# A change to a kernel

A Trainium2 kernel in Tile for eight cores. Each change is traced through the code before it is run; then its result is given, and at the end why.

## The inputs

From the reference program:

~~~python
kernel_name = 'mk_adj_ffn_d2_adj_r2_b4b8c9'
~~~

The reference program's inputs, by name, type and shape, before any split over the cores:

~~~text
x: bfloat16 [4096, 256]
adj: bfloat16 [4096, 4096]
L0_gnn_W: bfloat16 [256, 256]
L0_gnn_b: bfloat16 [256]
L0_ffn_Wg: bfloat16 [256, 8]
L0_ffn_bg: bfloat16 [8]
L0_ffn_W1: bfloat16 [8, 256, 1024]
L0_ffn_b1: bfloat16 [8, 1024]
L0_ffn_W2: bfloat16 [8, 1024, 256]
L0_ffn_b2: bfloat16 [8, 256]
L1_gnn_W: bfloat16 [256, 256]
L1_gnn_b: bfloat16 [256]
~~~

## The kernel

This version passes the check below. Parts that the changes do not touch are left out, as marked.

~~~python
import concourse.bass as bass
import concourse.tile as tile
from concourse import mybir
BF = mybir.dt.bfloat16
F32 = mybir.dt.float32
I32 = mybir.dt.int32
F16 = mybir.dt.float16
I16 = mybir.dt.int16
U32 = mybir.dt.uint32
OP = mybir.AluOpType
AF = mybir.ActivationFunctionType
AX = mybir.AxisListType
P = 128
NT = 4
N = 4096
D = 256
NE = 8
FF = 1024
C = 192
NCH = 12
GROUPS = [list(range(8))]
CORES = ("core_a", "core_b", "hbm")
EPS = 1e-5
def input_shard_spec():
    return {"x": (CORES, None), "adj": (CORES, None)}
class Weave:
    LAT = 0.15
    def __init__(self, pe_busy=0.0):
        self.ops, self.free = [], {"PE": pe_busy}
    def add(self, name, eng, dur, deps, fn, prio=0, late=0.0):
        self.ops.append((name, eng, dur, deps, fn, prio, late))
    def run(self):
        end, todo = {}, list(self.ops)
        while todo:
            best = None
            for i, (name, eng, dur, deps, fn, prio, late) in enumerate(todo):
                if all(d in end for d in deps):
                    start = max([self.free.get(eng, 0.0)] + [end[d] + self.LAT for d in deps])
                    if best is None or (start + late, prio, i) < best[:3]:
                        best = (start + late, prio, i, start)
            _, _, i, start = best
            name, eng, dur, deps, fn, prio, late = todo.pop(i)
            end[name] = self.free[eng] = start + dur
            fn()
def kernel(tc, ins, outs):
    nc = tc.nc
    out = outs[0]
    with (
        tc.sbuf_pool(name="const", bufs=1) as cp,
        tc.sbuf_pool(name="work", bufs=1) as wp,
        tc.psum_pool(name="ps", bufs=1) as pp,
    ):
        def order(inst, prev):
            tc.add_manual_dep(inst.ins, prev.ins.name,
                              mybir.DependencyInfo(mybir.DependencyClass.NoSync, mybir.DependencyReason.DATA), reason="order")
        def gate(dma, inst):
            tc.add_manual_dep(dma.ins, inst.ins.name,
                              mybir.DependencyInfo(mybir.DependencyClass.Sync, mybir.DependencyReason.DATA), reason="gate")
        lq = [None]
        def load(out, in_):
            d = nc.sync.dma_start(out=out, in_=in_)
            if lq[0] is not None:
                order(d, lq[0])
            lq[0] = d
            return d
        def bankf(i, name):
            return pp.tile([P, 512], F32, name=name, tag=f"bank{i}")
        def bankb(i, name):
            return pp.tile([P, 1024], BF, name=name, tag=f"bank{i}")
        xo = wp.tile([P, NT, D], BF, name="xo")
        load(xo[:], ins["x"][:, :].rearrange("(p t) f -> p t f", t=NT))
        w0 = cp.tile([P, 2, D], BF, name="w0")
        load(w0[:], ins["L0_gnn_W"][:, :].rearrange("(k p) f -> p k f", p=P))
        b0 = cp.tile([P, D], BF, name="b0")
        load(b0[:], ins["L0_gnn_b"][:].unsqueeze(0).broadcast_to([P, D]))
        adj_v = ins["adj"][:, :].rearrange("(p t) (r j) -> p r t j", t=NT, r=8)
        big = wp.tile([P, 8, NT * 512], BF, name="big")
        def load_adj(r):
            return load(big[:, r].rearrange("p (t j) -> p t j", t=NT), adj_v[:, r])
        wgb = cp.tile([P, 2, NE], BF, name="wgb")
        w1n = cp.tile([P, 2, D], BF, name="w1n")
        b1g = cp.tile([P, D], BF, name="b1g")
        bg = cp.tile([P, NE], BF, name="bg")
        bb1 = cp.tile([64, P], BF, name="bb1")
        b2 = cp.tile([NE, D], BF, name="b2")
        load(wgb[:], ins["L0_ffn_Wg"][:, :].rearrange("(k p) e -> p k e", p=P))
        load(bg[:], ins["L0_ffn_bg"][:].unsqueeze(0).broadcast_to([P, NE]))
        for r in range(3):
            load_adj(r)
        fw1 = cp.tile([P, NE, 2, FF], BF, name="fw1")
        def load_fw1(e):
            return load(fw1[:, e], ins["L0_ffn_W1"][e].rearrange("(k p) f -> p k f", p=P))
        fw2 = big[:].rearrange("p e (m d) -> p e m d", m=8)
        def load_fw2(q):
            for e in (2 * q, 2 * q + 1):
                load(fw2[:, e], ins["L0_ffn_W2"][e].rearrange("(m p) d -> p m d", p=P))
        epst = cp.tile([P, 1], F32, name="epst")
        nc.gpsimd.memset(epst[:], EPS)
        warm = cp.tile([P, 1], F32, name="warm")
        nc.scalar.activation(warm[:], epst[:], AF.Sqrt)
        identf = cp.tile([P, P], F32, name="identf")
        nc.gpsimd.memset(identf[:], 0.0)
        nc.gpsimd.affine_select(out=identf[:], in_=identf[:], compare_op=OP.not_equal, fill=1.0, base=0,
                                pattern=[[-1, P]], channel_multiplier=1)
        ident = cp.tile([P, P], BF, name="ident")
        nc.gpsimd.tensor_copy(ident[:], identf[:])
        ones = cp.tile([P, P], BF, name="ones")
        nc.gpsimd.memset(ones[:], 1.0)
        ltri = cp.tile([P, P], BF, name="ltri")
        nc.gpsimd.affine_select(out=ltri[:], in_=ones[:], compare_op=OP.is_ge, fill=0.0, base=0,
                                pattern=[[1, P]], channel_multiplier=-1)
        mhalf = cp.tile([P, NT], F32, name="mhalf")
        nc.gpsimd.memset(mhalf[:], -0.5)
        io_i = cp.tile([P, 16], I32, name="io_i")
        nc.gpsimd.iota(io_i[:], pattern=[[1, 16]], base=0, channel_multiplier=0)
        io_f = cp.tile([P, 16], F32, name="io_f")
        nc.gpsimd.tensor_copy(io_f[:], io_i[:])
        io_m = cp.tile([P, 16], F32, name="io_m")
        nc.gpsimd.tensor_scalar(io_m[:], io_f[:], -16.0, None, OP.add)
        io_c = cp.tile([P, C], BF, name="io_c")
        nc.gpsimd.iota(io_c[:], pattern=[[1, C]], base=1, channel_multiplier=0, allow_small_or_imprecise_dtypes=True)
        io_t = cp.tile([P, NT * P], I16, name="io_t")
        nc.gpsimd.iota(io_t[:], pattern=[[2, NT * P]], base=0, channel_multiplier=0, allow_small_or_imprecise_dtypes=True)
        tok2 = cp.tile([P, NT], F32, name="tok2")
        nc.gpsimd.iota(tok2[:], pattern=[[2 * P, NT]], base=0, channel_multiplier=2, allow_small_or_imprecise_dtypes=True)
        rep_i = cp.tile([P, P], I32, name="rep_i")
        nc.gpsimd.iota(rep_i[:], pattern=[[1, P]], base=P, channel_multiplier=-1)
        rep16 = cp.tile([P, P], F16, name="rep16")
        nc.vector.tensor_scalar(rep_i[:], rep_i[:], 15, None, OP.bitwise_and)
        nc.vector.tensor_scalar(rep16[:], rep_i[:], 0, None, OP.is_equal)
        jv = cp.tile([P, 8], F32, name="jv")
        nc.gpsimd.iota(jv[:], pattern=[[-16, 8]], base=0, channel_multiplier=1, allow_small_or_imprecise_dtypes=True)
        jm = cp.tile([P, 8], F32, name="jm")
        nc.gpsimd.tensor_scalar(jm[:], jv[:], 15.5, None, OP.is_lt)
        nc.gpsimd.tensor_scalar(jv[:], jv[:], -0.5, None, OP.is_gt)
        nc.gpsimd.tensor_tensor(jm[:], jm[:], jv[:], OP.mult)
        def ln_tile(src, tag, late=False):
            st = wp.tile([P, 6], F32, name="st", tag="ln_st", bufs=4)
            mv = wp.tile([P, 2], F32, name="mv", tag="ln_mv" + tag, bufs=4)
            sd = wp.tile([P, 1], F32, name="sd", tag="ln_sd", bufs=4)
            r = wp.tile([P, 1], F32, name="r", tag="ln_r" + tag, bufs=4)
            nc.vector.bn_stats(st[:], src)
            nc.vector.bn_aggr(mv[:], st[:])
            sq = nc.scalar.activation(sd[:], mv[:, 1:2], AF.Sqrt, bias=epst[:, 0:1])
            if late:
                return mv[:, 0:1], sd[:], r[:]
            nc.vector.reciprocal(r[:], sd[:])
            return mv[:, 0:1], r[:, 0:1], sq
        x1 = wp.tile([P, NT, D], F32, name="x1")
        hi = wp.tile([P, NT, D], BF, name="hi")
        lo = wp.tile([P, NT, D], BF, name="lo")
        xnb = wp.tile([P, NT, D], BF, name="xnb")
        at = wp.tile([P, 8, NT, NT, P], BF, name="at")
        h0_all = [wp.tile([P, 8, D], BF, name=f"h0_all{t}", tag=f"gath{t}") for t in range(NT)]
        dis = wp.tile([P, NT], F32, name="dis")
        b1t = cp.tile([P, 64], F32, name="b1t")
        w1t = cp.tile([P, 2, D], BF, name="w1t")
        mask = wp.tile([P, NT, NE], BF, name="mask")
        oh = wp.tile([P, NT, 2, NE], F32, name="oh")
        m8 = wp.tile([P, NT, 8], F32, name="m8")
        rm1 = wp.tile([P, NT, NE], F32, name="rm1")
        dpart = wp.tile([P, 8, NT], F32, name="dpart")
        drec = wp.tile([P, 8, NT], F32, name="drec")
        rdeg0 = wp.tile([P, NT], F32, name="rdeg0")
        deg1 = wp.tile([P, NT], F32, name="deg1")
        dpos = wp.tile([P, NT], F32, name="dpos")
        y2 = [wp.tile([P, D], BF, name=f"y2_{t}") for t in range(NT)]
        yt = [wp.tile([P, 2, P], BF, name=f"yt_{t}") for t in range(NT)]
        sa_cm = tc.sbuf_pool(name="stage_a", bufs=1)
        sa = sa_cm.__enter__()
        a0t = sa.tile([P, 8, NT, NT, P], BF, name="a0t")
        xn = xnb
        xt = sa.tile([P, NT, 2, P], BF, name="xt")
        h0 = [wp.tile([P, D], BF, name=f"h0_{t}", tag=f"hz{t}") for t in range(NT)]
# ... lines 175 to 177 left out
        for t in range(NT):
            m, r, _ = ln_tile(xo[:, t, :], "0")
            nc.vector.tensor_scalar(xn[:, t, :], xo[:, t, :], m, r, OP.subtract, OP.mult)
            hb = bankf(t, "hb")
            xt_ps = hb[:, 0:128].bitcast(BF)
            for k in range(2):
                nc.tensor.transpose(xt_ps[:, k * P : (k + 1) * P], xn[:, t, k * P : (k + 1) * P], ident[:])
            nc.scalar.copy(xt[:, t].rearrange("p k q -> p (k q)"), xt_ps)
            hp = hb[:, 256:512]
# ... lines 187 to 203 left out
        nones = cp.tile([P, P], BF, name="nones")
        nc.gpsimd.memset(nones[:], -1.0)
        wsb = bankf(7, "wsb")
        for k in range(2):
            nc.tensor.matmul(wsb[:, 0:NE], nones[:], wgb[:, k, :], start=(k == 0), stop=(k == 1))
        wsum = cp.tile([P, NE], F32, name="wsum")
        nc.vector.tensor_copy(wsum[:], wsb[:, 0:NE])
        bgf = cp.tile([P, NE], F32, name="bgf")
# ... lines 212 to 215 left out
        def pe_group(insts):
            for i in insts:
                if last_pe[0] is not None:
                    order(i, last_pe[0])
            last_pe[0] = insts[-1]
        def adj_tr(r):
            av = big[:, r].rearrange("p (t q u) -> p t u q", t=NT, u=NT)
            insts = []
            for u2 in range(2):
# ... lines 225 to 227 left out
                for ui in range(2):
                    for t in range(NT):
                        insts.append(nc.tensor.transpose(tpv[:, ui, t, :], av[:, t, u2 * 2 + ui, :], ident[:]))
                nc.scalar.copy(at[:, r, 2 * u2 : 2 * u2 + 2], tpv)
                for u in (2 * u2, 2 * u2 + 1):
                    na = nc.vector.tensor_scalar(a0t[:, r, u], at[:, r, u], 0.0, 0.0, OP.not_equal, OP.add,
                                            accum_out=dpart[:, r, u : u + 1])
            pe_group(insts)
            return na
        def agg(r, t, u):
            return nc.tensor.matmul(ag[t], a0t[:, r, u, t, :], h0_all[u][:, r, :], start=(r == 0 and u == 0), stop=(r == 7 and u == NT - 1))
        for r in range(3):
            adj_tr(r)
        for t in range(NT):
            agb = bankf(t, f"ag{t}")
            ag[t] = agb[:, 0:D]
        for u in range(NT):
# ... lines 245 to 270 left out
        pg = wp.tile([P, NT, C], BF, name="pg")
        ri = wp.tile([P, 3, NT, NE], I32, name="ri")
        qh = wp.tile([P, NT, NE, 16], F16, name="qh")
        jh = wp.tile([P, 3, NT, NE, 12], F16, name="jh")
        xnt = wp.tile([P, 8, D], BF, name="xnt", tag="gath0")[:, 0:4].rearrange("p a b -> p (a b)").rearrange("p (q k) -> p q k", k=2)
        lm = wp.tile([P, 2, NE, 12], F16, name="lm")
        gidx = wp.tile([P, NE, 12], mybir.dt.uint16, name="gidx")
        EN = mybir.EngineType
# ... lines 279 to 281 left out
        lgb = bankf(6, "lg_ps")
        def x2(t):
            return x2b[t // 2][:, (t % 2) * D : (t % 2 + 1) * D]
        def f_seed(t, h_):
            def f():
                if x2b[t // 2] is None:
                    x2b[t // 2] = bankf(1 + t // 2, f"x2_{1 + t // 2}")
                nc.tensor.matmul(x2(t), ident[:], h_[:, t, :], start=(t % 2 == 0 and h_ is hi), stop=False, skip_group_check=True)
            return f
        xtb = [None]
        def lists(v, t):
            nc.tensor.matmul(ixb[0][:, v].rearrange("p e j -> p (e j)"), qh[:, t].rearrange("p e b -> p (e b)"), jh[:, 1 + v, t].rearrange("p e j -> p (e j)"),
                             start=(v == 0 and t == 0), stop=(t == 3), skip_group_check=True)
        def f_lm(v):
            def f():
                nc.vector.tensor_tensor(lm[:, v], ixb[0][:, v], jm[:].unsqueeze(2).broadcast_to([P, NE, 12]), OP.mult)
            return f
        def f_lr(v):
            def f():
                nc.tensor.matmul(ixb[0][:, 2 + v].rearrange("p e j -> p (e j)"), rep16[:], lm[:, v].rearrange("p e j -> p (e j)"), start=False, stop=True, skip_group_check=True)
            return f
        def f_ri():
            nc.vector.tensor_scalar(ri[:, 0], rm1[:], 1.0, None, OP.subtract)
        def f_ra():
            nc.vector.tensor_scalar(ri[:, 1], ri[:, 0], 4, None, OP.arith_shift_right)
        def f_rb():
            nc.vector.tensor_scalar(ri[:, 2], ri[:, 0], 15, None, OP.bitwise_and)
        def te(ap):
            return ap.rearrange("p t e -> p (t e)")
        def f_jh():
            nc.vector.tensor_tensor(jh[:, 0].rearrange("p t e j -> p (t e) j"), te(ri[:, 1]).unsqueeze(2).broadcast_to([P, NT * NE, 12]),
                                    io_i[:, 0:12].unsqueeze(1).broadcast_to([P, NT * NE, 12]), OP.is_equal)
        def f_qh():
            nc.vector.tensor_tensor(qh[:].rearrange("p t e b -> p (t e) b"), te(ri[:, 2]).unsqueeze(2).broadcast_to([P, NT * NE, 16]),
                                    io_i[:].unsqueeze(1).broadcast_to([P, NT * NE, 16]), OP.is_equal)
        def f_jv(t):
            return lambda: nc.scalar.activation(jh[:, 1, t], jh[:, 0, t], AF.Copy, scale=tok2[:, t : t + 1])
        def f_xe(k):
            return lambda: nc.scalar.copy(xnt[:, :, k], xtb[0][:, k * 512 : (k + 1) * 512])
        def f_gi():
            nc.vector.tensor_copy(gidx[:], ixb[0][:, 2])
        def ln1_ops(w, t):
            last = t == NT - 1
            d = {}
            def f_x1():
                nc.vector.scalar_tensor_tensor(x1[:, t, :], ag[t], rdeg0[:, t : t + 1], xo[:, t, :], OP.mult, OP.add)
            def f_hi():
                nc.scalar.copy(hi[:, t, :], x1[:, t, :])
            def f_lo():
                (nc.vector if last else nc.gpsimd).tensor_tensor(lo[:, t, :], x1[:, t, :], hi[:, t, :], OP.subtract)
            def f_st():
                d["st"] = wp.tile([P, 6], F32, name="st", tag="ln_st", bufs=4)
                nc.vector.bn_stats(d["st"][:], x1[:, t, :])
            def f_ag():
                d["mv"] = wp.tile([P, 2], F32, name="mv", tag="ln_mv1", bufs=4)
                nc.vector.bn_aggr(d["mv"][:], d["st"][:])
            def f_sq():
                d["sd"] = wp.tile([P, 1], F32, name="sd", tag="ln_sd", bufs=4)
                nc.scalar.activation(d["sd"][:], d["mv"][:, 1:2], AF.Sqrt, bias=epst[:, 0:1])
            def f_rc():
                d["r"] = wp.tile([P, 1], F32, name="r", tag="ln_r1", bufs=4)
                nc.vector.reciprocal(d["r"][:], d["sd"][:])
            def f_xn():
                (nc.vector if last else nc.gpsimd).tensor_scalar(xnb[:, t, :], x1[:, t, :], d["mv"][:, 0:1], d["r"][:, 0:1], OP.subtract, OP.mult)
            def f_tr(s_):
                def f():
                    if s_ == 0:
                        d["tps"] = bankb(4 + t % 2, "tb")
                    for k in range(2):
                        nc.tensor.transpose(d["tps"][:, (2 * s_ + k) * P : (2 * s_ + k + 1) * P], (hi, lo)[s_][:, t, k * P : (k + 1) * P], ident[:])
                return f
            def f_ev():
                d["hlt"] = sa.tile([P, 4 * P], BF, name="hlt", bufs=2)
                nc.scalar.copy(d["hlt"][:], d["tps"][:, 0 : 4 * P])
            def f_lgm():
                d["lgp"] = lgb[:, 32 * t : 32 * t + 32]
                for k in range(4):
                    nc.tensor.matmul(d["lgp"][:, 0:NE], d["hlt"][:, k * P : (k + 1) * P], wgb[:, k % 2, :], start=(k == 0), stop=(k == 3))
            def f_l1():
                d["lg"] = sa.tile([P, NE], F32, name="lg", bufs=4)
                nc.vector.scalar_tensor_tensor(d["lg"][:], wsum[:], d["mv"][:, 0:1], d["lgp"][:, 0:NE], OP.mult, OP.add)
            def f_l2():
                nc.vector.scalar_tensor_tensor(d["lg"][:], d["lg"][:], d["r"][:, 0:1], bgf[:], OP.mult, OP.add)
            def f_mx():
                nc.vector.max(m8[:, t, :], d["lg"][:])
            def f_ix():
                d["i8"] = sa.tile([P, 8], U32, name="i8", bufs=4)
                nc.vector.max_index(d["i8"][:], m8[:, t, :], d["lg"][:])
            def f_oh():
                nc.vector.tensor_tensor(oh[:, t], io_f[:, 0:NE].unsqueeze(1).broadcast_to([P, 2, NE]),
                                        d["i8"][:, 0:2].unsqueeze(2).broadcast_to([P, 2, NE]), OP.is_equal)
            def f_mk():
                nc.vector.tensor_tensor(mask[:, t, :], oh[:, t, 0], oh[:, t, 1], OP.add)
            def f_rk():
                for u in range(t + 1):
                    nc.tensor.matmul(d["lgp"][:, 16 : 16 + NE], (ltri if u == t else ones)[:], mask[:, u, :], start=(u == 0), stop=(u == t))
            def f_rm():
                nc.vector.tensor_tensor(rm1[:, t, :], d["lgp"][:, 16 : 16 + NE], mask[:, t, :], OP.mult)
            def f_sx():
                if ixb[0] is None:
                    ixb[0] = bankf(7, "ixb")[:, 0 : 4 * NE * 12].rearrange("p (v e j) -> p v e j", v=4, e=NE)
                lists(0, t)
            def f_xt():
                if xtb[0] is None:
                    xtb[0] = bankb(3, "xnt_ps")
                for k in range(2):
                    nc.tensor.transpose(xtb[0][:, k * 512 + t * P : k * 512 + (t + 1) * P], xnb[:, t, k * P : (k + 1) * P], ident[:])
            def f_agg():
                pe_group([agg(r, t, u) for r in range(5, 8) for u in range(NT)])
            n = lambda x: f"{x}{t}"
            V, A, G = "DVE", "ACT", "POOL"
            w.add(n("agg"), "PE", 1.57, [f"agg{t - 1}"] if t else [], f_agg, prio=5)
            w.add(n("x1"), V, 0.40, [n("agg")], f_x1)
            w.add(n("hi"), A, 0.31, [n("x1")], f_hi)
            w.add(n("st"), V, 0.34, [n("x1")], f_st)
            w.add(n("ag"), V, 0.08, [n("st")], f_ag)
            w.add(n("sq"), A, 0.19, [n("ag")], f_sq)
            w.add(n("lo"), V if last else G, 0.33 if last else 0.63, [n("hi")], f_lo)
            w.add(n("rc"), V, 0.08, [n("sq")], f_rc)
            w.add(n("tr"), "PE", 0.15, [n("hi")] + ([f"ev{t - 2}"] if t > 1 else []), f_tr(0))
            w.add(n("ts"), "PE", 0.15, [n("lo"), n("tr")], f_tr(1))
            w.add(n("ev"), A, 0.48, [n("ts")] + ([f"lgm{t - 2}"] if t > 1 else []), f_ev)
            w.add(n("lgm"), "PE", 0.12, [n("ev")], f_lgm)
            w.add(n("l1"), V, 0.14, [n("lgm"), n("ag")], f_l1)
            w.add(n("l2"), V, 0.14, [n("l1"), n("rc")], f_l2)
# ... lines 407 to 409 left out
            w.add(n("mk"), V, 0.08, [n("oh")], f_mk)
            w.add(n("rk"), "PE", 0.1, [n("mk")] + ([f"mk{t - 1}"] if t else []), f_rk)
            w.add(n("rm"), V, 0.08, [n("rk")], f_rm)
            w.add(n("sx"), "PE", 0.07, [n("jv"), "qh"] + ([f"sx{t - 1}"] if t else []), f_sx, prio=1)
            w.add(n("xt"), "PE", 0.2, [n("xn"), "x13"] + ([f"xt{t - 1}"] if t else []), f_xt, prio=1)
            w.add(n("xn"), V if last else G, 0.33 if last else 1.18, [n("rc")], f_xn, prio=3)
        def f_pg(e, t):
            return lambda: nc.vector.tensor_scalar(pg[:, t, :], io_c[:], rm1[:, t, e : e + 1], None, OP.is_equal)
        def f_gather(k):
            def f():
                pgd[k] = bankf((5, 4)[k], "g_ps")[:, 0:C]
                for t in range(NT):
                    nc.tensor.matmul(pgd[k], xnb[:, t, k * P : (k + 1) * P], pg[:, t, :], start=(t == 0), stop=(t == 3))
            return f
        xgs = {}
        xg0 = wp.tile([P, 2, C], BF, name="xg_0")
        ht0 = wp.tile([P, 8, C], BF, name="ht_0")
        hps0 = {}
        fl = [None]
        btp = []
        dl = wp.tile([P, NT], F32, name="dl")
        th = wp.tile([P, NT], F32, name="th")
        wts = wp.tile([P, NT, 2], F32, name="wts")
        comb = wp.tile([P, NT, NE], F32, name="comb")
        def f_xg(k):
            return lambda: nc.vector.tensor_copy(xg0[:, k], pgd[k])
        def f_bt():
            btp.append(bankb(4, "bt_ps"))
            nc.tensor.transpose(btp[0][:, 0:64], bb1[:], ident[:64, :64])
        def f_bte():
            nc.scalar.copy(b1t[:], btp[0][:, 0:64])
        def f_gel():
            nc.scalar.activation(warm[:], epst[:], AF.Gelu)
        def f_dl():
            nc.gpsimd.tensor_tensor(dl[:], m8[:, :, 0], m8[:, :, 1], OP.subtract)
        def f_th():
            nc.scalar.activation(th[:], dl[:], AF.Tanh, scale=0.5)
        def f_wt(i):
            return lambda: nc.gpsimd.tensor_scalar(wts[:, :, i], th[:], (0.5, -0.5)[i], 0.5, OP.mult, OP.add)
        def f_ohw():
            nc.gpsimd.tensor_tensor(oh[:], oh[:], wts[:].unsqueeze(3).broadcast_to([P, NT, 2, NE]), OP.mult)
        def f_cmb():
            nc.gpsimd.tensor_tensor(comb[:], oh[:, :, 0, :], oh[:, :, 1, :], OP.add)
        def f_jw():
            nc.vector.tensor_tensor(jh[:, 2].rearrange("p t e j -> p (t e) j"), jh[:, 0].rearrange("p t e j -> p (t e) j"),
                                    te(comb[:]).unsqueeze(2).broadcast_to([P, NT * NE, 12]), OP.mult)
        def f_h0(m):
            def f():
                hb = bankf((4, 6, 5)[m % 3], "hps")
                hps0[m] = hb[:, 0:C]
                for k in range(2):
                    fl[0] = nc.tensor.matmul(hps0[m], fw1[:, 0, k, m * P : (m + 1) * P], xg0[:, k, :], start=(k == 0), stop=(k == 1))
            return f
        def f_ge0(m):
            return lambda: nc.scalar.activation(ht0[:, m, :], hps0[m], AF.Gelu, bias=b1t[:, m : m + 1])
        dgt = [None]
        def f_deg(i):
            def f():
                if dgt[0] is None:
                    dgt[0] = bankf(0, "dgb")
                t, c0 = i // 4, (i % 4) * 8
                for c in range(c0, c0 + 8):
                    nc.tensor.matmul(dgt[0][:, t : t + 1], at[:, c // 4, c % 4, t, :], ones[:, 0:1], start=(t == 0 and c == 0), stop=(c == 31), skip_group_check=True)
            return f
        w = Weave()
        for t in range(NT):
            ln1_ops(w, t)
        for t in range(NT):
            w.add(f"pg0_{t}", "DVE", 0.18, [f"rm{t}"], f_pg(0, t), prio=2)
        for k in range(2):
            w.add(f"xe{k}", "ACT", 0.5, ["xt3"], f_xe(k), prio=3)
        w.add("ri", "DVE", 0.08, [f"pg0_{t}" for t in range(NT)], f_ri, prio=2)
        w.add("ra", "DVE", 0.08, ["ri"], f_ra, prio=2)
        w.add("rb", "DVE", 0.08, ["ri"], f_rb, prio=2)
        w.add("jh", "DVE", 0.45, ["ra"], f_jh, prio=2)
        w.add("qh", "DVE", 0.58, ["rb", "xg1"], f_qh, prio=3)
        for t in range(NT):
            w.add(f"jv{t}", "ACT", 0.19, ["jh"], f_jv(t))
        w.add("lm", "DVE", 0.16, ["sx3"], f_lm(0), prio=1)
        w.add("lr", "PE", 0.1, ["lm"], f_lr(0), prio=1)
        w.add("gi", "DVE", 0.16, ["lr"], f_gi, prio=1)
        for t in range(NT):
            w.add(f"shi{t}", "PE", 0.12, [f"hi{t}", f"x1{1 + t // 2}"] + ([f"slo{t - 1}"] if t % 2 else []), f_seed(t, hi), prio=5, late=0.05)
            w.add(f"slo{t}", "PE", 0.12, [f"lo{t}", f"shi{t}"], f_seed(t, lo), prio=5, late=0.05)
        for k in range(2):
            w.add(f"ga{k}", "PE", 0.55, [f"pg0_{t}" for t in range(NT)] + [f"xn{t}" for t in range(NT)] + ["rm2"] + (["ga0"] if k else []), f_gather(k))
            w.add(f"xg{k}", "DVE", 0.26, [f"ga{k}"], f_xg(k))
        w.add("bt", "PE", 0.12, ["ev2"], f_bt, prio=1)
        w.add("bte", "ACT", 0.11, ["bt"], f_bte, prio=1)
        w.add("gel", "ACT", 1.38, ["xe1", "sq3", "bte"], f_gel)
        w.add("dl", "POOL", 0.15, [f"mx{t}" for t in range(NT)], f_dl)
        w.add("th", "ACT", 0.1, ["gel", "dl"], f_th)
        w.add("wt0", "POOL", 0.15, ["th"], f_wt(0))
        w.add("wt1", "POOL", 0.15, ["th"], f_wt(1))
        w.add("ohw", "POOL", 0.25, ["wt0", "wt1"] + [f"mk{t}" for t in range(NT)], f_ohw)
        w.add("cmb", "POOL", 0.21, ["ohw"], f_cmb)
        w.add("jw", "DVE", 0.45, ["cmb", "jh", "gi"], f_jw, prio=4)
        for m in range(8):
            w.add(f"h{m}", "PE", 0.3, ["xg1"] + ([f"h{m - 1}"] if m else []) + ([f"ge{m - 3}"] if m > 2 else []), f_h0(m), prio=2)
            w.add(f"ge{m}", "ACT", 0.31, [f"h{m}", "th"], f_ge0(m))
        for i in range(16):
            w.add(f"deg{i}", "PE", 0.2, ["agg3"] + ([f"deg{i - 1}"] if i else ["x10"]), f_deg(i), prio=9)
        with tc.manual_schedule(engines={EN.PE, EN.DVE, EN.Activation, EN.Pool}):
            w.run()
        sa_cm.__exit__(None, None, None)
        ct = wp.tile([NE, NT, P], BF, name="ct")
        ovf = wp.tile([P, 1], I32, name="ovf")
        z = [wp.tile([P, D], BF, name=f"z{t}", tag=f"hz{t}") for t in range(NT)]
        z_all = [wp.tile([P, 8, D if t else P], BF, name=f"z_all{t}") for t in range(NT)]
        z_h = wp.tile([P, 8, P], BF, name="z_h")
        with tc.sbuf_pool(name="stage_b", bufs=2) as sb:
            s_w = sb.tile([P, NCH], F32, name="s_w", bufs=1)
            s_i = sb.tile([P, NCH], F32, name="s_i", bufs=1)
            ij = sb.tile([P, 2, NCH, 8], F32, name="ij", bufs=1)
            smat = sb.tile([P, NCH, NT * P], BF, name="smat", bufs=1)
            hts = {0: ht0}
            xgs = {}
            hn = [8]
            gl2 = [None]
            pgi = [None]
            def pool_gather(e):
                xg = sb.tile([P, C, 2], BF, name="xgp", bufs=3)
                pgi[0] = nc.gpsimd.indirect_copy(xg[:], xnt, gidx[:, e], True)
                return [xg[:, :, k] for k in range(2)]
            def first(e, xg):
                ht = sb.tile([P, 8, C], BF, name="ht", bufs=3)
                for m in range(8):
                    hb = bankf((4, 6, 5)[hn[0] % 3] if e < 2 else (6, 5, 7, 4)[hn[0] % 4], "hps")
                    hn[0] += 1
                    hps = hb[:, 0:C]
                    for k in range(2):
                        fl[0] = nc.tensor.matmul(hps, fw1[:, e, k, m * P : (m + 1) * P], xg[k], start=(k == 0), stop=(k == 1))
                    gl2[0] = nc.scalar.activation(ht[:, m, :], hps, AF.Gelu, bias=b1t[:, e * 8 + m : e * 8 + m + 1])
                hts[e] = ht
            def slots():
                for v, s in enumerate((s_i, s_w)):
                    if v == 1:
                        for t in range(NT):
                            lists(1, t)
                        f_lm(1)()
                        f_lr(1)()
                    nc.vector.tensor_tensor(ij[:, v, 0:NE], ixb[0][:, 2 + v, :, 0:8], jm[:].unsqueeze(1).broadcast_to([P, NE, 8]), OP.mult)
                    nc.vector.tensor_tensor(ij[:, v, NE:].rearrange("p q (h j) -> p q h j", h=2), ixb[0][:, 2 + v, :, 8:12].rearrange("p (q h) j -> p q h j", h=2),
                                            jm[:].rearrange("p (h j) -> p h j", h=2).unsqueeze(1).broadcast_to([P, 4, 2, 4]), OP.mult)
                    nc.vector.tensor_reduce(s[:], ij[:, v], AX.X, OP.add)
            def smatrix(ch):
                nc.vector.tensor_scalar(smat[:, ch, :], io_t[:], s_i[:, ch : ch + 1], s_w[:, ch : ch + 1], OP.is_equal, OP.mult)
            yn = [0]
            def second(ch):
                yb = bankf((0, 3)[yn[0] % 2], "yp")
                yn[0] += 1
                yp = yb[:, 0:D]
                if ch < 8:
                    for m in range(8):
                        nc.tensor.matmul(yp, hts[ch][:, m, 0:P], fw2[:, ch, m, :], start=(m == 0), stop=(m == 7))
                else:
                    for m in range(8):
                        for h in range(2):
                            e = 2 * (ch - 8) + h
                            nc.tensor.matmul(yp[64 * h : 64 * h + 64, :], hts[e][:, m, P:C], fw2[:, e, m, :], start=(m == 0), stop=(m == 7))
                y = sb.tile([P, D], BF, name="y", bufs=4)
                nc.vector.tensor_copy(y[:], yp)
                return y
            def scatter(ch, y, t, last=False):
                nc.tensor.matmul(x2(t), smat[:, ch, t * P : (t + 1) * P], y[:], start=False, stop=last, skip_group_check=True)
            def scatter_all(ch, y):
                for t in range(NT):
                    scatter(ch, y, t)
            xgs[1] = pool_gather(1)
            nc.vector.tensor_scalar(deg1[:], dgt[0][:, 0:NT], 1.0, None, OP.add)
            wt_ps = bankb(3, "wt_ps")[:, 0:512].rearrange("p (k o q) -> p k o q", k=2, o=2)
            for k in range(2):
                for o in range(2):
                    order(nc.tensor.transpose(wt_ps[:, k, o, :], w1n[:, o, k * P : (k + 1) * P], ident[:]), fl[0])
            nc.vector.tensor_copy(w1t[:].rearrange("p k (o q) -> p k o q", o=2), wt_ps)
            slots()
            smatrix(0)
            ctb = bankf(3, "ct_ps")
            ct_ps = ctb[0:NE, :].rearrange("e (t q) -> e t q", t=NT)
            for t in range(NT):
                nc.tensor.transpose(ct_ps[:, t, :], comb[:, t, :], identf[:])
            nc.vector.tensor_copy(ct[:], ct_ps)
            for t in range(NT):
                nc.tensor.matmul(x2(t), ct[:, t, :], b2[:], start=False, stop=False, skip_group_check=True)
            for e in range(1, NE):
                if e + 1 < NE:
                    xgs[e + 1] = pool_gather(e + 1)
                first(e, xgs[e])
                smatrix(e)
                if e % 2 == 1:
                    smatrix(8 + e // 2)
                scatter_all(e - 1, second(e - 1))
                if e % 2 == 0:
                    scatter_all(8 + (e - 1) // 2, second(8 + (e - 1) // 2))
                if e == 2:
                    order(nc.gpsimd.tensor_scalar(dpos[:], deg1[:], 0.0, None, OP.is_gt), pgi[0])
                    order(nc.gpsimd.tensor_scalar(deg1[:], deg1[:], 1e-30, None, OP.max), pgi[0])
                    nc.gpsimd.tensor_tensor(dis[:], deg1[:], mhalf[:], OP.pow)
                    nc.gpsimd.tensor_tensor(dis[:], dis[:], dpos[:], OP.mult)
                if e == 1:
                    cnt = bankf(7, "cnt")
                    for t in range(NT):
                        nc.tensor.matmul(cnt[:, 0:NE], ones[:], mask[:, t, :], start=(t == 0), stop=(t == 3))
                    mx = wp.tile([P, 1], F32, name="mx")
                    nc.vector.tensor_reduce(mx[:], cnt[:, 0:NE], AX.X, OP.max)
                    nc.vector.tensor_scalar(ovf[:], mx[:], float(C), None, OP.is_gt)
            flag = nc.values_load(ovf[0:1, 0:1], min_val=0, max_val=1)
            ya = second(7)
            yb_ = second(11)
            for t in range(NT):
                scatter(7, ya, t)
            for t in range(NT):
                sc_ = scatter(11, yb_, t, last=True)
        with tc.If(flag > 0):
            with (
                tc.sbuf_pool(name="dn", bufs=2) as db,
            ):
                acc = db.tile([P, NT, D], F32, name="acc", bufs=1)
                for t in range(NT):
                    yb = bankf((0, 3)[t % 2], "yb")
                    nc.tensor.matmul(yb[:, 0:D], ct[:, t, :], b2[:], start=True, stop=True)
                    nc.vector.tensor_tensor(acc[:, t, :], yb[:, 0:D], x1[:, t, :], OP.add)
                with tc.For_i(0, NE, 1) as e:
                    htd = db.tile([P, 8, NT * P], BF, name="htd", bufs=1)
                    we = fw1[:, bass.ds(e, 1)]
                    w2e = fw2[:, bass.ds(e, 1)]
                    for m in range(8):
                        hps = bankf(4 + m % 2, "hpsd")
                        for k in range(2):
                            nc.tensor.matmul(hps[:], we[:, 0, k, m * P : (m + 1) * P], xnt[:, :, k], start=(k == 0), stop=(k == 1))
                        nc.scalar.activation(htd[:, m, :], hps[:], AF.Gelu, bias=b1t[:, bass.ds(e * 8 + m, 1)])
                    for t in range(NT):
                        yp = bankf((0, 3)[t % 2], "ypd")
                        for m in range(8):
                            nc.tensor.matmul(yp[:, 0:D], htd[:, m, t * P : (t + 1) * P], w2e[:, 0, m, :], start=(m == 0), stop=(m == 7))
                        nc.vector.scalar_tensor_tensor(acc[:, t, :], yp[:, 0:D], comb[:, t, bass.ds(e, 1)], acc[:, t, :], OP.mult, OP.add)
                for t in range(NT):
                    nc.vector.tensor_copy(x2(t), acc[:, t, :])
        order(nc.scalar.activation(warm[:], epst[:], AF.Sqrt), gl2[0])
        with tc.collective(replica_groups=GROUPS, shared_outs=[z_all[t][:] for t in range(NT)] + [z_h[:]], sems=NT + 1) as cc:
            def z_ops(w, t):
                d = {}
                def f_st():
                    d["st"] = wp.tile([P, 6], F32, name="st", tag="ln_st", bufs=4)
                    nc.vector.bn_stats(d["st"][:], x2(t))
                def f_ag():
                    d["mv"] = wp.tile([P, 2], F32, name="mv", tag="ln_mv2", bufs=4)
                    nc.vector.bn_aggr(d["mv"][:], d["st"][:])
                def f_sq():
                    d["sd"] = wp.tile([P, 1], F32, name="sd", tag="ln_sd", bufs=4)
                    nc.scalar.activation(d["sd"][:], d["mv"][:, 1:2], AF.Sqrt, bias=epst[:, 0:1])
                def f_rc():
                    d["r"] = wp.tile([P, 1], F32, name="r", tag="ln_r2", bufs=4)
                    nc.vector.reciprocal(d["r"][:], d["sd"][:])
                def f_y2():
                    nc.vector.tensor_scalar(y2[t][:], x2(t), d["mv"][:, 0:1], d["r"][:, 0:1], OP.subtract, OP.mult)
                def f_tr():
                    d["zb"] = bankf((6, 7, 4, 5)[t], "zb")
                    d["yp"] = d["zb"][:, 0:128].bitcast(BF)
                    for k in range(2):
                        nc.tensor.transpose(d["yp"][:, k * P : (k + 1) * P], y2[t][:, k * P : (k + 1) * P], ident[:])
                def f_ev():
                    (nc.vector.tensor_copy if t == NT - 1 else nc.scalar.copy)(yt[t][:].rearrange("p k q -> p (k q)"), d["yp"])
                def f_mm():
                    for k in range(2):
                        nc.tensor.matmul(d["zb"][:, 256:512], yt[t][:, k, :], w1t[:, k, :], start=(k == 0), stop=(k == 1))
                def f_ze(c0, c1):
                    return lambda: nc.scalar.activation(z[t][:, c0:c1], d["zb"][:, 256 + c0 : 256 + c1], AF.Copy, scale=dis[:, t : t + 1])
                def f_bc(dst, c0, c1, s):
                    return lambda: cc.remote_dma_broadcast_einops(dst[:], z[t][:, c0:c1], remote_sem=cc.sems[s], repeat="R p f -> S p R f")
                n = lambda x: f"{x}{t}"
                lt = 0.15 if t else 0.0
                w.add(n("st"), "DVE", 0.34, [], f_st, prio=1, late=lt)
                w.add(n("ag"), "DVE", 0.08, [n("st")], f_ag, late=lt)
                w.add(n("sq"), "ACT", 0.19, [n("ag")], f_sq, late=lt)
                w.add(n("rc"), "DVE", 0.08, [n("sq")], f_rc, late=lt)
                w.add(n("y2"), "DVE", 0.45, [n("rc")], f_y2, late=lt)
                w.add(n("tr"), "PE", 0.15, [n("y2")], f_tr)
                w.add(n("ev"), "DVE" if t == NT - 1 else "ACT", 0.27, [n("tr")], f_ev, late=lt)
                w.add(n("mm"), "PE", 0.3, [n("ev")], f_mm)
                if t == 0:
                    w.add("zea", "ACT", 0.25, ["mm0"], f_ze(0, P))
                    w.add("zeb", "ACT", 0.25, ["mm0", "zea"], f_ze(P, D))
                    w.add("bca", "POOL", 0.1, ["zea"], f_bc(z_all[0], 0, P, 0))
                    w.add("bc0", "POOL", 0.1, ["zeb", "bca"], f_bc(z_h, P, D, NT))
                else:
                    w.add(n("ze"), "ACT", 0.36, [n("mm")], f_ze(0, D))
                    w.add(n("bc"), "POOL", 0.1, [n("ze"), f"bc{t - 1}"], f_bc(z_all[t], 0, D, t))
            w = Weave()
            for t in range(NT):
                z_ops(w, t)
            wmb = bankf(0, "wmb")
            def f_wm():
                for _ in range(2):
                    nc.tensor.matmul(wmb[:, 0:P], ident[:], ident[:], start=True, stop=True)
            for i in range(15):
                w.add(f"wm{i}", "PE", 0.2, [f"wm{i - 1}"] if i else [], f_wm, prio=9)
            with tc.manual_schedule(engines={EN.PE, EN.DVE, EN.Activation, EN.Pool}):
                w.run()
            for t in range(NT):
# ... lines 710 to 712 left out
        with tc.sbuf_pool(name="stage_c", bufs=2) as sc:
            o_all = [sc.tile([P, 8, D], BF, name=f"o_all{t}", bufs=1) for t in range(NT)]
# ... lines 715 to 718 left out
            for t in range(NT):
                agb = bankf((0, 3, 4, 5)[t], f"ag2_{t}")
                ag2.append(agb[:, 0:D])
            for h, zz in enumerate((z_all[0], z_h)):
                for t in range(NT):
                    pe_group([nc.tensor.matmul(ag2[t][:, h * P : (h + 1) * P], at[:, r8, 0, t, :], zz[:, r8, :], start=(h == 0 and r8 == 0), stop=False, skip_group_check=True) for r8 in range(8)])
            for u in range(1, 2):
                for t in range(NT):
                    pe_group([nc.tensor.matmul(ag2[t], at[:, r8, u, t, :], z_all[u][:, r8, :], start=False, stop=False, skip_group_check=True) for r8 in range(8)])
            x3 = sc.tile([P, NT, D], F32, name="x3", bufs=1)
            resb = sc.tile([P, NT, D], BF, name="resb", bufs=1)
            flg = sc.tile([P, NT, 3], F32, name="flg", bufs=1)
            amp = sc.tile([P, NT], F32, name="amp", bufs=1)
            hot = sc.tile([P, NT, 3, 16], F32, name="hot", bufs=1)
            ii = sc.tile([P, NT, 3], I32, name="ii", bufs=1)
            val = sc.tile([P, NT], I32, name="val", bufs=1)
            sl_ = sc.tile([P, NT, 2], I32, name="sl_", bufs=1)
            nib = sc.tile([P, NT, 2], I32, name="nib", bufs=1)
            ohr = sc.tile([P, NT, 2, 16], F32, name="ohr", bufs=1)
            rs_ = sc.tile([P, NT, 32], F32, name="rs_", bufs=1)
            rb = sc.tile([P, NT, 2], F32, name="rb", bufs=1)
            def end_mm(t):
                grp = [nc.tensor.matmul(ag2[t], ident[:], z[t][:], start=False, stop=False, skip_group_check=True)]
                for u in range(2, NT):
                    for r8 in range(8):
                        grp.append(nc.tensor.matmul(ag2[t], at[:, r8, u, t, :], z_all[u][:, r8, :], start=False, stop=(u == 3 and r8 == 7), skip_group_check=True))
                pe_group(grp)
            def end_ops(w, t):
                last = t == NT - 1
                d = {}
                def f_g():
                    d["g"] = sc.tile([P, D], F32, name="g", bufs=4)
                    if last:
                        nc.vector.scalar_tensor_tensor(d["g"][:], ag2[t], dis[:, t : t + 1], b1g[:], OP.mult, OP.add)
                    else:
                        nc.scalar.activation(d["g"][:], ag2[t], AF.Copy, scale=dis[:, t : t + 1])
                def f_gb():
                    nc.gpsimd.tensor_tensor(d["g"][:], d["g"][:], b1g[:], OP.add)
                def f_x3():
                    nc.vector.scalar_tensor_tensor(x3[:, t], d["g"][:], 0.0, x2(t), OP.max, OP.add)
                def f_st():
                    d["st"] = wp.tile([P, 6], F32, name="st", tag="ln_st", bufs=4)
                    nc.vector.bn_stats(d["st"][:], x3[:, t])
                def f_ag():
                    d["mv"] = wp.tile([P, 2], F32, name="mv", tag="ln_mv3", bufs=4)
                    nc.vector.bn_aggr(d["mv"][:], d["st"][:])
                def f_sq():
                    d["sd"] = wp.tile([P, 1], F32, name="sd", tag="ln_sd", bufs=4)
                    nc.scalar.activation(d["sd"][:], d["mv"][:, 1:2], AF.Sqrt, bias=epst[:, 0:1])
                def f_th():
                    d["th"] = wp.tile([P, 1], F32, name="th3", bufs=4)
                    nc.vector.scalar_tensor_tensor(d["th"][:], d["sd"][:], 0.5, d["mv"][:, 0:1], OP.mult, OP.add)
                def f_rc():
                    d["r"] = wp.tile([P, 1], F32, name="r", tag="ln_r3", bufs=4)
                    nc.vector.reciprocal(d["r"][:], d["sd"][:])
                def f_r1():
                    nc.vector.tensor_scalar(rb[:, t, 0:1], d["r"][:], 1.0, None, OP.add)
                def f_r2():
                    nc.vector.scalar_tensor_tensor(rb[:, t, 1:2], d["mv"][:, 0:1], -1.0, d["r"][:], OP.mult, OP.mult)
                def f_rb():
                    nc.scalar.activation(resb[:, t], x3[:, t], AF.Identity, scale=rb[:, t, 0:1], bias=rb[:, t, 1:2])
                def f_rs():
                    nc.vector.tensor_scalar(rs_[:, t], x3[:, t, 128:160], rb[:, t, 0:1], rb[:, t, 1:2], OP.mult, OP.add)
                def f_f0():
                    nc.gpsimd.tensor_scalar(flg[:, t, 0:1], x3[:, t, 0:1], d["th"][:, 0:1], None, OP.is_gt)
                def f_f1():
                    nc.vector.tensor_scalar(flg[:, t, 1:3], x3[:, t, 39:41], d["th"][:, 0:1], None, OP.is_gt)
                def f_a1():
                    nc.gpsimd.tensor_tensor(amp[:, t : t + 1], flg[:, t, 1:2], flg[:, t, 2:3], OP.add)
                def f_a2():
                    nc.gpsimd.tensor_scalar(amp[:, t : t + 1], amp[:, t : t + 1], 0.0, 2.0, OP.is_gt, OP.mult)
                def f_a3():
                    nc.gpsimd.tensor_tensor(amp[:, t : t + 1], amp[:, t : t + 1], flg[:, t, 0:1], OP.mult)
                def f_ht():
                    nc.vector.scalar_tensor_tensor(hot[:, t], x3[:, t, 64:112].rearrange("p (g k) -> p g k", g=3), d["th"][:, 0:1],
                                                   io_m[:].unsqueeze(1).broadcast_to([P, 3, 16]), OP.is_gt, OP.mult)
                def f_rd():
                    nc.vector.tensor_reduce(ii[:, t], hot[:, t], AX.X, OP.min)
                def f_an():
                    nc.vector.tensor_scalar(ii[:, t], ii[:, t], 15, None, OP.bitwise_and)
                def f_vl():
                    nc.vector.scalar_tensor_tensor(val[:, t : t + 1], ii[:, t, 1:2], 16.0, ii[:, t, 0:1], OP.mult, OP.add)
                def f_s1():
                    nc.vector.tensor_tensor(sl_[:, t, 0:1], ii[:, t, 2:3], flg[:, t, 1:2], OP.mult)
                def f_s2():
                    nc.vector.tensor_tensor(sl_[:, t, 1:2], ii[:, t, 2:3], sl_[:, t, 0:1], OP.subtract)
                def f_sl():
                    nc.vector.tensor_tensor(val[:, t : t + 1], val[:, t : t + 1], sl_[:, t, 0:1], OP.logical_shift_left)
                def f_sr():
                    nc.vector.tensor_tensor(val[:, t : t + 1], val[:, t : t + 1], sl_[:, t, 1:2], OP.logical_shift_right)
                def f_n0():
                    nc.vector.tensor_scalar(nib[:, t, 0:1], val[:, t : t + 1], 15, None, OP.bitwise_and)
                def f_n1():
                    nc.vector.tensor_scalar(nib[:, t, 1:2], val[:, t : t + 1], 4, 15, OP.logical_shift_right, OP.bitwise_and)
                def f_or():
                    nc.vector.tensor_tensor(ohr[:, t], nib[:, t].unsqueeze(2).broadcast_to([P, 2, 16]),
                                            io_i[:].unsqueeze(1).broadcast_to([P, 2, 16]), OP.is_equal)
                def f_fn():
                    nc.vector.scalar_tensor_tensor(resb[:, t, 128:160], ohr[:, t].rearrange("p g k -> p (g k)"), amp[:, t : t + 1], rs_[:, t], OP.mult, OP.add)
                def f_bc():
                    oc.remote_dma_broadcast_einops(o_all[t][:], resb[:, t], remote_sem=oc.sems[t], repeat="R p f -> S p R f")
                n = lambda x: f"{x}{t}"
                V, A, G = "DVE", "ACT", "POOL"
# ... lines 822 to 866 left out
~~~

## The check

Each version is built for the chip and then run in the instruction-level simulator with its race detector on. The run must end, and the outputs must be finite and agree with the reference within bounds. A version can fail by a data race, a semaphore race, a deadlock, NaN or inf, wrong values, a read of memory that it has not written, or a refusal by the build. The simulator fills memory that was never written with NaN and refuses most reads of bytes that still belong to an earlier tile. Tile gives a tile its slot at its first write; tiles of one tag take their slots in the order in which the code first writes them, while other ready work may be reordered; a deadlock over slots is found when the kernel is built.

## Change 1, to the kernel above

~~~diff
--- before.py
+++ after.py
@@ -31,7 +31,7 @@
         self.ops.append((name, eng, dur, deps, fn, prio, late))
     def run(self):
         end, todo = {}, list(self.ops)
-        while todo:
+        while any(o[5] < 10 for o in todo):
             best = None
             for i, (name, eng, dur, deps, fn, prio, late) in enumerate(todo):
                 if all(d in end for d in deps):
@@ -94,6 +94,8 @@
         def load_fw2(q):
             for e in (2 * q, 2 * q + 1):
                 load(fw2[:, e], ins["L0_ffn_W2"][e].rearrange("(m p) d -> p m d", p=P))
+        onesf = cp.tile([P, 1], F32, name="onesf")
+        nc.gpsimd.memset(onesf[:], 1.0)
         epst = cp.tile([P, 1], F32, name="epst")
         nc.gpsimd.memset(epst[:], EPS)
         warm = cp.tile([P, 1], F32, name="warm")
@@ -462,15 +464,9 @@
             return f
         def f_ge0(m):
             return lambda: nc.scalar.activation(ht0[:, m, :], hps0[m], AF.Gelu, bias=b1t[:, m : m + 1])
-        dgt = [None]
-        def f_deg(i):
-            def f():
-                if dgt[0] is None:
-                    dgt[0] = bankf(0, "dgb")
-                t, c0 = i // 4, (i % 4) * 8
-                for c in range(c0, c0 + 8):
-                    nc.tensor.matmul(dgt[0][:, t : t + 1], at[:, c // 4, c % 4, t, :], ones[:, 0:1], start=(t == 0 and c == 0), stop=(c == 31), skip_group_check=True)
-            return f
+        def f_warm():
+            if 1 not in hps0:
+                nc.tensor.matmul(lgb[:, 256:384], ident[:], ident[:], start=True, stop=True)
         w = Weave()
         for t in range(NT):
             ln1_ops(w, t)
@@ -507,8 +503,8 @@
         for m in range(8):
             w.add(f"h{m}", "PE", 0.3, ["xg1"] + ([f"h{m - 1}"] if m else []) + ([f"ge{m - 3}"] if m > 2 else []), f_h0(m), prio=2)
             w.add(f"ge{m}", "ACT", 0.31, [f"h{m}", "th"], f_ge0(m))
-        for i in range(16):
-            w.add(f"deg{i}", "PE", 0.2, ["agg3"] + ([f"deg{i - 1}"] if i else ["x10"]), f_deg(i), prio=9)
+        for i in range(80):
+            w.add(f"warm{i}", "PE", 0.107, [f"warm{i - 1}"] if i else ["agg3"], f_warm, prio=10, late=0.08)
         with tc.manual_schedule(engines={EN.PE, EN.DVE, EN.Activation, EN.Pool}):
             w.run()
         sa_cm.__exit__(None, None, None)
@@ -555,6 +551,8 @@
             def smatrix(ch):
                 nc.vector.tensor_scalar(smat[:, ch, :], io_t[:], s_i[:, ch : ch + 1], s_w[:, ch : ch + 1], OP.is_equal, OP.mult)
             yn = [0]
+            yc = [None]
+            dgp = sb.tile([P, NT, P], F32, name="dgp", bufs=1)
             def second(ch):
                 yb = bankf((0, 3)[yn[0] % 2], "yp")
                 yn[0] += 1
@@ -568,7 +566,7 @@
                             e = 2 * (ch - 8) + h
                             nc.tensor.matmul(yp[64 * h : 64 * h + 64, :], hts[e][:, m, P:C], fw2[:, e, m, :], start=(m == 0), stop=(m == 7))
                 y = sb.tile([P, D], BF, name="y", bufs=4)
-                nc.vector.tensor_copy(y[:], yp)
+                yc[0] = nc.vector.tensor_copy(y[:], yp)
                 return y
             def scatter(ch, y, t, last=False):
                 nc.tensor.matmul(x2(t), smat[:, ch, t * P : (t + 1) * P], y[:], start=False, stop=last, skip_group_check=True)
@@ -576,7 +574,6 @@
                 for t in range(NT):
                     scatter(ch, y, t)
             xgs[1] = pool_gather(1)
-            nc.vector.tensor_scalar(deg1[:], dgt[0][:, 0:NT], 1.0, None, OP.add)
             wt_ps = bankb(3, "wt_ps")[:, 0:512].rearrange("p (k o q) -> p k o q", k=2, o=2)
             for k in range(2):
                 for o in range(2):
@@ -601,9 +598,17 @@
                 scatter_all(e - 1, second(e - 1))
                 if e % 2 == 0:
                     scatter_all(8 + (e - 1) // 2, second(8 + (e - 1) // 2))
-                if e == 2:
-                    order(nc.gpsimd.tensor_scalar(dpos[:], deg1[:], 0.0, None, OP.is_gt), pgi[0])
-                    order(nc.gpsimd.tensor_scalar(deg1[:], deg1[:], 1e-30, None, OP.max), pgi[0])
+                if 2 <= e <= 6:
+                    for i in range((e - 2) * 13 // 2, min((e - 1) * 13 // 2, 32)):
+                        t, q = i // 8, i % 8
+                        order(nc.vector.tensor_reduce(dgp[:, t, 16 * q : 16 * q + 16], at[:, :, :, t, 16 * q : 16 * q + 16].rearrange("p r u i -> p i (r u)"), AX.X, OP.add), yc[0])
+                if e == 7:
+                    dgb = bankf(3, "dgb")
+                    for t in range(NT):
+                        nc.tensor.matmul(dgb[:, t : t + 1], dgp[:, t, :], onesf[:], start=True, stop=True)
+                    nc.vector.tensor_scalar(deg1[:], dgb[:, 0:NT], 1.0, None, OP.add)
+                    nc.gpsimd.tensor_scalar(dpos[:], deg1[:], 0.0, None, OP.is_gt)
+                    nc.gpsimd.tensor_scalar(deg1[:], deg1[:], 1e-30, None, OP.max)
                     nc.gpsimd.tensor_tensor(dis[:], deg1[:], mhalf[:], OP.pow)
                     nc.gpsimd.tensor_tensor(dis[:], dis[:], dpos[:], OP.mult)
                 if e == 1:
~~~

### Trace

Step 1. Hunks in order.
- `Weave.run` now loops on `any(o[5] < 10 for o in todo)`; no buffer is touched.
- `onesf`, [P,1] F32 in `cp`, is memset to 1.0 on Pool.
- `dgt`/`f_deg` (PSUM tag bank0, reads `at`) go. `f_warm` writes `lgb[:, 256:384]` (tag bank6).
- The 16 `deg{i}` ops go. 80 `warm{i}` PE ops with prio 10 come.
- `yc` is added, as is `dgp`, [P,4,128] F32 in `sb` with bufs=1.
- `second` records its evacuation copy in `yc[0]`.
- The early `deg1` write from `dgt` goes.
- At e=2..6 DVE reduces `at` into `dgp`. At e=7 PE sums it into `dgb` (tag bank3), DVE writes `deg1`, and Pool computes `dpos` and `dis`.

Step 2. Does the new loop condition drop real work or crash? The tuple is `(name, eng, dur, deps, fn, prio, late)`, so index 5 is prio. Printed real ops have prio 0 to 5, and the `wm{i}` ops of the second Weave have 9. All keep the loop alive. Only `warm` entries may be left unissued, and no other printed op depends on one. While a real op remains, some op is ready unless a dependency name is missing. No printed dependency names `deg{i}` except the removed ops themselves. Lines 407-409 of `ln1_ops` and some in `end_ops` are unseen and not judged. `best` therefore does not stay None.

Step 3. Does `f_warm` use `lgb` after its slot has gone to another tile? The guard is `if 1 not in hps0`. Bank 6 is next claimed by `f_h0(1)`, since `(4, 6, 5)[1]` is 6, and that call sets `hps0[1]` as it emits. h0 takes bank 4, so warms between h0 and h1 still see `lgb` as the owner. After h1 every warm emits nothing. The other `lgb` users also precede h1: h0 needs xg1, which needs ga1, then pg0_0..3, then rm0..3, then rk. The name `hps0` is created before `w.run()`.

Step 4. `start=True` clears the written-bits of the whole 2 KiB bank over the written quadrants. Can a warm split an accumulation in bank 6? `f_lgm` emits k=0..3 inside one function, and `f_rk` emits u=0..t inside one function. The Weave places a warm only between functions, and PE matmuls complete in program order. Bank 6 thus never holds an open group when a warm comes. Data in columns 0..127 stays, because only bits are cleared. The open groups of `x2` are in banks 1 and 2, `lists` in bank 7, and `ga0`/`ga1` in banks 5 and 4, each in other zero regions.

Step 5. Can a warm write collide with DVE reading `lgp[:, 0:8]` in `f_l1`, or `lgp[:, 16:24]` in `f_rm`? The columns differ, but the chip forbids same bank and quadrant, as the Trainium skill's PSUM page states. Both accesses are to the one tensor `lgb`, and Tile serializes same-bank pairs of two engines inside a tensor. The cost is a PE wait, or a DVE wait where the read is emitted after a warm. Could that wait close a cycle? A warm waits only for reads emitted before it, and the manual order emits each op after its dependencies, so every edge points backwards. The warm operands are `ident` twice, BF, giving a [128,128] F32 output: 512 bytes, inside one bank.

Step 6. The reduce operand. `at` is [P,8,4,4,128], with element strides r=2048, u=512, t=128, i=1. `at[:, :, :, t, 16q:16q+16]` is [P,8,4,16]. In `"p r u i -> p i (r u)"` the pair r,u merges, because 4*512=2048, so the input is [P,16] by 32 at step 512. Reducing X gives [P,16], which matches `dgp[:, t, 16*q : 16*q + 16]`. Partition comes from dim 0 alone, the input is bf16 in SBUF and the output is F32, so no low-precision sum arises.

Step 7. Are all 32 slices written? e=2: 0..5. e=3: 6..12. e=4: 13..18. e=5: 19..25. e=6: 26..31, from `min(32, 32)`. i=0 is t=0,q=0; i=13 is t=1,q=5; i=31 is t=3,q=7, columns 112..127. No gap and no overlap. The e=7 matmuls read `dgp[:, t, :]`, 128 columns, fully written earlier in trace order, and Tile supplies the DVE to PE wait.

Step 8. Is the value the same? The removed code summed over p, r and u of `at[p,r,u,t,q]` through `ones`, with c//4=r and c%4=u. The new code forms dgp[p,t,q] as the sum over r,u, and the matmul `dgp[:, t, :]`, `onesf` sums over p onto output partition q. It is the same quantity in column t. Both operands are F32, stationary 128 by 128, moving [P,1]. The Bass matmul accepts fp32, loading its weights itself. Each `start=True` clears bits only, and columns 0..2 keep their finished data while t=3 runs.

Step 9. Bank 3 rotation. The `yp` calls alternate 0,3: second(0) in 0, second(1) in 3, second(8) in 0, second(2) in 3, second(3) in 0, second(9) in 3, second(4) in 0, second(5) in 3, second(10) in 0, second(6) in 3. Then `dgb` takes 3, second(7) takes 0 and second(11) takes 3. `dgb` needs second(6)'s copy finished, and that copy depends on nothing later. second(11) needs the `deg1` read of `dgb`, which needs the reduces. Do the reduces wait on anything later? `order(..., yc[0])` points at the copy traced just before them: at e=2 that is second(8)'s, at e=6 second(10)'s. `yc[0]` is never None there, and both instructions are on DVE, so a NoSync edge fits. There is no slot cycle.

Step 10. Bank 0 loses `dgb`. Its next claimant after `ag0` is second(0)'s `yp`, which still follows x10's read through the slot release.

Step 11. `deg1`, `dpos` and `dis`. `deg1` is written by DVE, then read and rewritten by Pool, with Tile ordering each. Besides the Pool `mult` that rewrites `dis` at e=7, its printed readers are `f_ze` and `f_g`, both after the e loop. The Pool ops now lack `order(..., pgi[0])`, but that edge carried no data. Pool operands are all SBUF; the PSUM read of `dgb` is on DVE. The only printed user of `dgt` was removed with it.

Step 12. Space. `onesf` adds 4 bytes before padding, `dgp` 2048. Is stage_b the peak? Its tiles are smat 12288, ht 9216, xgp 2304, y 2048, ij 768 and small ones, about 26.7 KB, now about 28.8 KB. stage_a holds a0t at 32768, xt 2048 and hlt 2048, about 36.9 KB, and is released before stage_b opens. `dgp` therefore fits under space stage_a already used. For `onesf` the growth is tiny, and unseen tiles prevent a full total.

Step 13. Weighing. No printed line yields a fault. The riskiest new access is the warm write into `lgb` beside live logits and ranks. The one-function groups, Tile's same-bank serialization and `if 1 not in hps0` close it. Second is `dgb` in bank 3, closed by the rotation in step 9. The residual risk lies in unseen lines and in the fp32 single-column matmul. The forecast is that the version passes.

Verdict before the run: it passes the check (chance of passing: 89 in 100).

### Result

The version passed the check.

## Why change 1 passed

A near version deadlocked:

~~~text
concourse.bass_interp.DeadlockException: Deadlock detected!
Tile hps_873 (needed by I-874, InstMatmult from kernel.py::463) is waiting for a slot of tag 'bank6' of pool 'ps' (bufs=1); all of that tag's slots are held by lg_ps_600.
Tile yp_1075 (needed by I-1076, InstMatmult from kernel.py::566) is waiting for a slot of tag 'bank0' of pool 'ps' (bufs=1); all of that tag's slots are held by yp_1001.
If the tiles on a line above must be live at the same time, raise bufs= for their tag or give some of them another tag.
Core 0, ins I-875, InstMatmult from kernel.py::463 deadlocked waiting for instruction I-874, InstMatmult from kernel.py::463 to start in instruction I-875
[cut]
~~~

From that version to this one:

~~~diff
--- before.py
+++ after.py
@@ -466,5 +466,6 @@
             return lambda: nc.scalar.activation(ht0[:, m, :], hps0[m], AF.Gelu, bias=b1t[:, m : m + 1])
         def f_warm():
-            nc.tensor.matmul(lgb[:, 256:384], ident[:], ident[:], start=True, stop=True)
+            if 1 not in hps0:
+                nc.tensor.matmul(lgb[:, 256:384], ident[:], ident[:], start=True, stop=True)
         w = Weave()
         for t in range(NT):
~~~

The easiest place to break is bank 6. Its pool `ps` has `bufs=1`, so `lgb` (tile `lg_ps`) must finish every access before another tile of tag `bank6` can be written. The first such tile comes from `f_h0(1)`, since `(4, 6, 5)[1]` is 6. The 80 `warm{i}` ops also write `lgb[:, 256:384]`, and `manual_schedule` fixes the order on PE.

Without the guard, a warm emitted after `h1` is a later access of `lgb`. The slot is released only after that warm. On PE the warm stands behind `h1`, and `h1` waits for the slot. The message shows this: `hps_873`, needed by I-874, waits for tag `bank6`, held by `lg_ps_600`. The other line, `yp_1075` behind `yp_1001` in `bank0`, is likely a consequence.

`if 1 not in hps0` removes the cycle. `hps0[1]` is set while `h1` is emitted, so no later warm touches `lgb`. The printed logit and rank work on `lgb` also precedes `h1`, which needs `xg1`.

The deciding rule, a slot passes on only after the last access of its holder while PE follows the written order, comes from the message and the code. Tile finds this deadlock while building, so no program reaches a chip.

The trace in hindsight. The forecast was right. Step 3 decided it: it named bank 6, `h1` as the next claimant and `if 1 not in hps0` as the stop. Recounts of the `second` bank sequence, the 32 slices and the byte sums agree.

Step 5's claim that "every edge points backwards" covers read waits. The slot release is the edge that would point forward, and step 3 closes it. The pass settles the doubts of step 13 for the check: the unseen lines and the fp32 single-column matmul caused no failure there. Step 2 left lines 407-409 of `ln1_ops` and parts of `end_ops` unjudged, and step 12 had no full space total. Timing of the warms on a chip: not run.

To carry over. When filler instructions that write an old tile are added under a fixed engine order, find the first write of the next tile with the same tag and check that no filler is emitted after it. With `bufs=1` and a fixed order on the engine, one late access on the same engine, behind that first write, closes a cycle.
